# A change to a kernel

A Trainium2 kernel in raw Bass. Each change is traced through the code before it is run; then its result is given, and at the end why.

## The inputs

From the reference program:

~~~python
kernel_name = 'mk_gnn_preln_d2_gnn_r32_62fa8a'
~~~

The reference program's inputs, by name, type and shape:

~~~text
x: float32 [1250, 128]
src: int32 [20000]
dst: int32 [20000]
edge_attr_4: float32 [20000, 4]
L0_gnn_W: float32 [128, 128]
L0_gnn_b_W: float32 [128]
L0_gnn_a_src: float32 [128]
L0_gnn_a_dst: float32 [128]
L0_gnn_a_b: float32 [1]
L0_gnn_res_W: float32 [128, 128]
L0_gnn_res_b: float32 [128]
L0_gnn_Wi: float32 [384, 128]
L0_gnn_Wh_g: float32 [384, 128]
L0_gnn_bi: float32 [384]
L0_gnn_bh: float32 [384]
L1_gnn_W_edge: float32 [4, 128, 128]
L1_gnn_b_edge: float32 [4, 128]
L1_gnn_W_ih: float32 [384, 128]
L1_gnn_W_hh: float32 [384, 128]
L1_gnn_b_ih: float32 [384]
L1_gnn_b_hh: float32 [384]
~~~

## The kernel

This version passes the check below. Parts that the changes do not touch are left out, as marked.

~~~python
from contextlib import ExitStack
from collections import namedtuple
from itertools import accumulate, groupby
import numpy as np
import concourse.bass as bass
from concourse import mybir
ALU = mybir.AluOpType
ACT = mybir.ActivationFunctionType
AX = mybir.AxisListType
F32 = mybir.dt.float32
F16 = mybir.dt.float16
BF16 = mybir.dt.bfloat16
# ... lines 13 to 15 left out
P = 128
# ... lines 17 to 20 left out
NT = -(-N // P)
NP = NT * P
# ... lines 23 to 34 left out
WIN = 64
SUB = WIN // 2
NW = NP // WIN
# ... lines 38 to 42 left out
CELLS = NT * WIN
# ... lines 44 to 50 left out
CHUNKS = ((0, 256), (256, 256), (512, 192), (704, 192), (896, 192), (1088, N - 1088))
NC1 = len(CHUNKS)
NG = NC1 // 2
RARE = 4
NSLOT = 26
SLOT_0 = ET - NSLOT
RARE_SPANS = ((0, 16), (13, NSLOT))
# ... lines 58 to 63 left out
SLOPE = 0.2
RISE = 1.0 - SLOPE
# ... lines 66 to 72 left out
B_W, A_SRC, A_DST, B_RES, B_GI, B_GH, B_IH, B_HH, B_EDGE, NB = 0, 1, 2, 3, 4, 7, 10, 13, 16, 20
def build(nc, x, src, dst, attr, W, b_W, a_src, a_dst, a_b, res_W, res_b, Wi, Wh_g, bi, bh,
          W_edge, b_edge, W_ih, W_hh, b_ih, b_hh, out):
    with ExitStack() as ctx:
        def sb(name, shape, dt):
            return ctx.enter_context(nc.sbuf_tensor(name, shape, dt))
# ... lines 79 to 84 left out
        ident = sb("ident", [P, P], F32)
        diff = sb("diff", [P, P], F32)
        ones = sb("ones", [P, P], F32)
# ... lines 88 to 96 left out
        ident16 = sb("ident16", [P, P], F16)
        a_rows = sb("a_rows", [P, P], F32)
# ... lines 99 to 101 left out
        def carve(shape, dt, size):
            lo, n = used[0], size * int(np.prod(shape))
# ... lines 104 to 143 left out
        count = tallies[:, 0:2 * NT * P].bitcast(F32)
        excess = tallies[:, 2 * NT * P:3 * NT * P]
        probT = tallies[:, 3 * NT * P:5 * NT * P].bitcast(F32)
        count_sum = sb("count_sum", [P, NT], F32)
        excess_sum = sb("excess_sum", [P, NT], F32)
        nibbles = sb("nibbles", [P, 2, NT, NP], U16)
        A8 = nibbles[:].rearrange("p a i n -> p (a i n)").bitcast(F8).rearrange(
# ... lines 151 to 153 left out
        uu = cell_f[:, 6 * CH:7 * CH]
        aS = sb("aS", [P, 2, CH], F32)
        rz = sb("rz", [P, 2, 2, CH], F32)
        dd = sb("dd", [P, CH], F32)
# ... lines 158 to 164 stand in the diff
        logit_col = sb("logit_col", [P, 1], F32)
        lmax_col = sb("lmax_col", [P, 1], F32)
        shift_col = sb("shift_col", [P, 1], F32)
        lane_no = exp_b[:, 0:P * LANE_PART // 2].bitcast(F16).rearrange("p (l k) -> p l k", l=P)
        denom = sb("denom", [P, 1], F32)
        denom_r = sb("denom_r", [P, 1], F32)
        s_dst = sb("s_dst", [P, NT], F32)
        s_lift = sb("s_lift", [P, NT], F32)
        s_src = sb("s_src", [P, NT], F32)
        s_up = sb("s_up", [P, NT], F32)
        s_gain = sb("s_gain", [P, NT], F32)
# ... lines 176 to 182 stand in the diff
        xn = sb("xn", [P, NT, P], F32)
        hn = sb("hn", [P, NT, P], F32)
        hT = sb("hT", [P, NP], F32)
        w_gat = sb("w_gat", [P, P + 2], F32)
        b_cols = sb("b_cols", [P, P], F32)
        b_diag = sb("b_diag", [P, P], F32)
        proj = sb("proj", [P, 4], F32)
        dst_bias = sb("dst_bias", [P, 1], F32)
        Wh = sb("Wh", [P, NT, P + 1], F32)
        attn = sb("attn", [P, NT, P], F32)
        biasT = probT
        h1 = sb("h1", [P, NP], F32)
# ... lines 195 to 208 left out
        sums = spare[:, 0:2 * TYPES * NP].bitcast(F32).rearrange("p (t n) -> p t n", t=TYPES)
        lane_slot = spare[:, 2 * TYPES * NP:2 * TYPES * NP + SLOW * P].bitcast(BF16).rearrange(
            "p (u l) -> p u l", u=SLOW)
        at = 2 * TYPES * NP + SLOW * P
# ... lines 213 to 224 left out
        slot_i = [b[:, q * NSLOT:(q + 1) * NSLOT].bitcast(I32) for b, n in ((diff, 4), (b_cols, 3)) for q in range(n)]
# ... lines 226 to 233 left out
        big = ps("big", [P, 4, 512])
        small = ps("small", [P, 4, 512])
        psA, psB, psC, psD = (small[:, q] for q in range(4))
        smallf = small[:].rearrange("p b c -> p (b c)")
        bigf = big[:].rearrange("p b c -> p (b c)")
        L = sems("ld_", "attr src dst x w0 w1 w2 w3 w4 w5 w6 bias ab out")
# ... lines 240 to 246 stand in the diff
        G = sems("g_", "a_ps aS gates rz z uu vv n dd ee h turn")
        T = sems("t_", "ps full hi lo")
        X = sems("x_", "ps sum stats mv var rstd norm hn hT_ps hT")
# ... lines 250 to 252 left out
        Z = sems("z_", "plain flat lift bent start weights cells slot pair window counts sums kept biased zero nodes nodes_sb taken")
        table_rows = [nc.dram_tensor(f"messages_{q}", (TYPES * NP, 2 * P), F16) for q in range(2)]
# ... lines 255 to 257 left out
        def there(n):
            return not isinstance(n, int) or 0 <= n < NT
        def later(n, k=1):
            return not isinstance(n, int) or n >= k
# ... lines 262 to 268 left out
        def window_hots(j, starts):
            for b, first in enumerate(starts):
                before = HOTS_BEFORE[2 * j + b]
                for lo in range(0, TILES[2 * j + b], 2):
                    tiles = [nc.s_assert_within(first + u, 0, ETP - 1, skip_runtime_bounds_check_because=
                                                "a start plus its tiles ends within ETP")
                             for u in range(lo, min(lo + 2, TILES[2 * j + b]))]
                    yield b, before + lo, tiles
# ... lines 277 to 289 left out
            return max(c for c in range(NC1) if CHUNKS[c][0] <= last)
        def gather_bank(s, c):
            lo = start(1, c) - start(1, c // 2 * 2)
# ... lines 293 to 298 stand in the diff
            sp.wait_ge(C.pads, 4)
            for v, t, s in ((dst, dst_r, L.dst), (src, src_r, L.src)):
                sp.dma_start(t[:, 0], v[0:P * P].rearrange("(k e) -> k e", e=P)).then_inc(s, 16)
# ... lines 302 to 314 left out
            def message_rows(s):
                for i in range(NT):
                    sp.wait_ge(T.lo, NT * s + i + 1)
# ... lines 318 to 336 left out
        def _(pool):
# ... lines 338 to 345 left out
            g.iota(base_w[:], pattern=[[CELLS, NW]], base=0, channel_multiplier=0, **kw).then_inc(C.iota, 1)
# ... lines 347 to 352 left out
            g.memset(ones[:], 1.0).then_inc(C.const, 1)
            g.memset(Wh[:, :, P:P + 1], 1.0).then_inc(C.const, 1)
# ... lines 355 to 368 left out
            g.tensor_tensor(edge_sq[:], edge_sq[:], edge_b[:], ALU.add).then_inc(E1.link, 1)
            pool.wait_ge(E1.link, 2)
            g.tensor_tensor(edge_q[:, 0:2], edge_sq[:, 0:2], edge_sq[:, 2:4], ALU.add).then_inc(E1.link, 1)
            pool.wait_ge(E1.link, 3)
            g.tensor_tensor(edge_q[:, 2:3], edge_q[:, 0:1], edge_q[:, 1:2], ALU.add).then_inc(E1.link, 1)
            pool.wait_ge(E1.link, 4)
            g.tensor_scalar(edge_q[:, 2:3], edge_q[:, 2:3], 1e-30, None, ALU.add).then_inc(E1.link, 1)
            pool.wait_ge(E1.link, 5)
            g.tensor_tensor(edge_q[:, 3:4], edge_q[:, 2:3], power[:, 0:1], ALU.pow).then_inc(E1.bound, 1)
            pool.wait_ge(E1.scale, 1)
            g.tensor_tensor(edge_b[:], be, edge_up[:, 0:1].to_broadcast([P, TYPES]), ALU.mult).then_inc(E1.bias, 1)
# ... lines 380 to 416 left out
        def _(act):
            a = nc.scalar
            a.dma_start(wn[:, W_GAT], W).then_inc(L.w0, 16)
            a.dma_start(brow[B_W:B_W + 1], b_W.rearrange("(a d) -> a d", a=1)).then_inc(L.bias, 16)
            a.dma_start(brow[A_SRC:A_SRC + 1], a_src.rearrange("(a d) -> a d", a=1)).then_inc(L.bias, 16)
            a.dma_start(brow[A_DST:A_DST + 1], a_dst.rearrange("(a d) -> a d", a=1)).then_inc(L.bias, 16)
            a.dma_start(brow[B_RES:B_RES + 1], res_b.rearrange("(a d) -> a d", a=1)).then_inc(L.bias, 16)
            for v, at in ((bi, B_GI), (bh, B_GH), (b_ih, B_IH), (b_hh, B_HH)):
                a.dma_start(brow[at:at + 3], v.rearrange("(a d) -> a d", d=P)).then_inc(L.bias, 16)
            a.dma_start(ab_col[:], a_b.rearrange("(a b) -> a b", a=1).to_broadcast([P, 1])).then_inc(L.ab, 16)
            a.dma_start(wn[:, W_RES], res_W).then_inc(L.w1, 16)
            a.dma_start(brow[B_EDGE:B_EDGE + TYPES], b_edge).then_inc(L.bias, 16)
# ... lines 429 to 436 left out
            a.copy(fields[:, 2], psD[:, 0:ETP]).then_inc(S0.fields, 1)
            a.copy(fields[:, 1], psC[:, 0:ETP]).then_inc(S0.fields, 1)
            def layernorm_relu(tiles):
                for i in tiles:
                    last = a.activation(hn[:, i], xn[:, i], ACT.Relu, bias=nmr[:, i:i + 1],
                                        scale=rstd[:, i:i + 1])
                return last
            def evac(J, half):
# ... lines 445 to 448 left out
                a.copy(o.rearrange("p i (b d) -> p b i d", b=2),
                       big[:, 2 * half:2 * half + 2, 0:HALF].rearrange("p b (i d) -> p b i d", d=SUB)
                       ).then_inc(K.evac, 1)
            def window_cells(j):
                a.activation(cell_w[:, j % CELL_SETS], fields[:, 2], ACT.Copy,
                             bias=-float(CELLS * j)).then_inc(K.cellw, 1)
            def counts_out(n, total=None):
                act.wait_ge(K.countT, n + 1)
                if later(n):
                    act.wait_ge(K.probs, n)
                a.activation(count[:], smallf[:, 0:NP], ACT.Copy, accum_out=total).then_inc(K.counted, 1)
            def excesses(n):
                act.wait_ge(K.counted, n + 1)
                if n > 0:
                    act.wait_ge(K.excess, n)
                a.activation(excess[:], count[:], ACT.Relu, bias=few[:, 0:1],
                             accum_out=excess_sum[:, n:n + 1]).then_inc(K.excess, 1)
            def slow_absences(J):
                act.wait_ge(K.countT, NT + J + 1)
                act.wait_ge(K.exps, J)
                a.activation(absent[:], smallf[:, 0:NP], ACT.Relu, bias=far[:, 0:1], scale=-FAR).then_inc(K.absent, 1)
            def slow_exponentials(J):
                act.wait_ge(Z.bent, J + 1)
                act.wait_ge(K.shift, J + 1)
                act.wait_ge(K.probT, NT + J)
                a.activation(exp_a[:], bent[:], ACT.Exp, bias=shift_col[:, 0:1]).then_inc(K.exps, 1)
            def probs_out(n):
                act.wait_ge(K.probT, n + 1)
                if later(n):
                    act.wait_ge(K.agg, n)
                a.copy(probT[:], smallf[:, 0:NP]).then_inc(K.probsb, 1)
            def attn_out(n, J):
                act.wait_ge(K.recip, n + 1)
                a.activation(attn[:, bass.ds(J, 1)].rearrange("p a d -> p (a d)"), psD[:, 0:P], ACT.Copy,
                             scale=denom_r[:, 0:1]).then_inc(K.attn, 1)
            def turn(J):
                if there(J - 1):
                    evac(J - 1, 1)
# ... lines 487 to 495 stand in the diff
                    window_cells(2 * J + 4)
# ... lines 497 to 502 stand in the diff
            a.copy(bcol[:], psA[:, 2 * P:2 * P + NB]).then_inc(S0.bias_sb, 1)
            act.wait_ge(C.const, 5)
            act.wait_ge(S0.bias_sb, 1)
            a.activation(b_cols[:], ones[:], ACT.Copy, scale=bcol[:, B_W:B_W + 1]).then_inc(S0.b_cols, 1)
            act.wait_ge(C.ident, 1)
            a.activation(b_diag[:], ident[:], ACT.Copy, scale=bcol[:, B_W:B_W + 1]).then_inc(S0.b_diag, 1)
            act.wait_ge(S0.proj_ps, 1)
            a.copy(proj[:], psA[:, 0:4]).then_inc(S0.proj, 1)
            act.wait_ge(S0.proj, 1)
            act.wait_ge(L.ab, 16)
# ... lines 513 to 519 stand in the diff
            act.wait_ge(S0.norm, 1)
            layernorm_relu(range(NT)).then_inc(S0.hn, 1)
            act.wait_ge(S0.h_T, 1)
            a.copy(hT[:], smallf[:, 0:NP]).then_inc(S0.h_sb, 1)
# ... lines 524 to 526 left out
            act.wait_ge(S0.Wh_ps, 1)
            act.wait_ge(S0.folded, 1)
            tiles3 = small[:, 0:3, 0:3 * (P + 2)].rearrange("p b (i o) -> p b i o", o=P + 2)
            a.copy(Wh[:, 0:9, 0:P].rearrange("p (b i) o -> p b i o", b=3), tiles3[:, :, :, 0:P])
            a.copy(Wh[:, 9, 0:P], psD[:, 0:P]).then_inc(S0.Wh, 1)
            a.activation(s_dst[:, 0:9].rearrange("p (b i) -> p b i", b=3), tiles3[:, :, :, P], ACT.Identity,
                         bias=dst_bias[:, 0:1])
            a.activation(s_dst[:, 9:10], psD[:, P:P + 1], ACT.Identity, bias=dst_bias[:, 0:1])
            a.activation(s_src[:, 0:9].rearrange("p (b i) -> p b i", b=3), tiles3[:, :, :, P + 1], ACT.Identity,
                         bias=proj[:, 2:3])
            a.activation(s_src[:, 9:10], psD[:, P + 1:P + 2], ACT.Identity, bias=proj[:, 2:3]).then_inc(S0.s_dst, 1)
            act.wait_ge(L.w6, 16)
            for t in range(TYPES):
                last = a.activation(squares[:, t], wn[:, W_EDGE + t], ACT.Square, accum_out=edge_sq[:, t:t + 1])
            last.then_inc(E1.sq, 1)
            turn(0)
# ... lines 543 to 551 stand in the diff
                last = a.activation(Wh[:, i], Wh[:, i], ACT.Copy, scale=s_gain[:, i:i + 1])
            last.then_inc(S0.gained, 1)
            act.wait_ge(E1.scale, 1)
            a.activation(wn[:, W_EDGE:NWT], wn[:, W_EDGE:NWT], ACT.Copy, scale=edge_up[:, 0:1]).then_inc(E1.wide, 1)
            act.wait_ge(E1.bias, 1)
            for t in range(TYPES):
                last = a.activation(spread[:, t], ident[:], ACT.Copy, scale=edge_b[:, t:t + 1])
            last.then_inc(E1.spread, 1)
            act.wait_ge(E1.w_T, 1)
            a.copy(wT[:, W_EDGE:NWT], psD.rearrange("p (t o) -> p t o", o=P)).then_inc(E1.w_sb, 1)
            turn(2)
            act.wait_ge(E1.rows_ps, 1)
            a.copy(edge_rows[:], psD).then_inc(E1.rows, 1)
            for J in range(3, NT):
                turn(J)
            def attention_in(g, c):
# ... lines 568 to 570 left out
                a.activation(aS[:, g % 2], big[:, c % 2, 0:CH], ACT.Identity,
                             bias=bcol[:, B_RES:B_RES + 1]).then_inc(G.aS, 1)
            def cell_gates(layer, g, q, k, w, first=False):
# ... lines 574 to 577 left out
                a.activation(rz[:, q, 0, 0:w], bank_rz[:, 0:w], ACT.Tanh, bias=gb[:, layer, 0:1], scale=0.5)
                a.activation(hnb[:, q, 0:w], bank_n[:, CH:CH + w], ACT.Identity, bias=gb[:, layer, 3:4],
                             scale=0.5).then_inc(G.rz, 1)
                a.activation(rz[:, q, 1, 0:w], bank_rz[:, CH:CH + w], ACT.Tanh, bias=gb[:, layer, 1:2],
                             scale=0.5).then_inc(G.z, 1)
# ... lines 583 to 589 left out
            def first_new(c):
                cell_new(c, c % 2, CH, c < 2)
            def second_norm(y, c):
                act.wait_ge(X.norm, y + 1)
                for i in (2 * c, 2 * c + 1):
                    last = a.activation(hn[:, i], x1[:, i], ACT.Relu, bias=nmr[:, i:i + 1], scale=rstd[:, i:i + 1])
                last.then_inc(X.hn, 1)
            def second_h(y, c):
                act.wait_ge(X.hT_ps, y + 1)
                a.copy(h1[:, c * CH:(c + 1) * CH], big[:, c % 2, 0:CH]).then_inc(X.hT, 1)
            def split_hi(s, i):
# ... lines 601 to 625 stand in the diff
            attention_in(3, 3)
            second_norm(1, 1)
            first_gates(3)
            first_new(3)
# ... lines 630 to 633 left out
            first_new(4)
# ... lines 635 to 662 left out
            def slow_step(s, parity):
                with act.Fori(0, NT) as J:
                    with act.Fori(0, TYPES) as t:
# ... lines 666 to 669 left out
                        a.copy(o[:, bass.ds(t * NP + J * P, P)], psB[:, 0:P]).then_inc(Z.kept, 1)
# ... lines 671 to 673 left out
                    cell_new(NCH * (s + 2) + c, q, CH)
                act.wait_ge(Z.nodes, s + 1)
                a.copy(hn[:], bigf[:, 0:NP].rearrange("p (i d) -> p i d", d=P)).then_inc(Z.nodes_sb, 1)
# ... lines 677 to 682 stand in the diff
                for i in range(NT):
                    last = a.activation(Wh[:, i], Wh[:, i], ACT.Copy, scale=s_gain[:, i:i + 1])
                last.then_inc(Z.plain, 1)
                a.activation(s_flat[:], s_rows[:], ACT.Copy, scale=SLOPE).then_inc(Z.flat, 1)
                with act.Fori(0, NT) as J:
# ... lines 688 to 691 left out
                    probs_out(NT + J)
                    attn_out(NT + J, J)
# ... lines 694 to 706 left out
        def _(dve):
# ... lines 708 to 714 left out
            v.tensor_scalar(ident[:], diff[:], 0.0, None, ALU.is_equal).then_inc(C.ident, 1)
            v.tensor_scalar(ident16[:], diff[:], 0.0, UNIT, ALU.is_equal, ALU.mult).then_inc(C.ident16, 1)
# ... lines 717 to 748 left out
            v.scalar_tensor_tensor(fields_r[:, 1], notb[:, 2], float(BASE ** 3 - BASE ** 2), fields_r[:, 1],
                                   ALU.mult, ALU.add).then_inc(S0.rows, 1)
# ... lines 751 to 757 left out
            def edge_scales():
# ... lines 759 to 762 left out
                v.tensor_scalar(down, up, -1.0, float(263 << 23), ALU.mult, ALU.add).then_inc(E1.scale, 1)
            dve.wait_ge(S0.stats, 1)
            v.tensor_scalar(var_e[:], mv[:, :, 1], EPS, None, ALU.add).then_inc(S0.var, 1)
# ... lines 766 to 793 left out
            def gate_biases():
                dve.wait_ge(S0.bias_sb, 1)
                for l, (gi, gh) in enumerate(((B_GI, B_GH), (B_IH, B_HH))):
                    link(v.tensor_tensor(gb[:, l, 0:2], bcol[:, gi:gi + 2], bcol[:, gh:gh + 2], ALU.add))
# ... lines 798 to 811 left out
            def read_digits(n):
                dve.wait_ge(K.evac, 2 * n + 2)
                pk = packed.rearrange("p (i d) -> p i d", i=NT)
                v.tensor_scalar(nibbles[:, 0, :, n * P:(n + 1) * P], pk, LOW_NIBBLES, None, ALU.bitwise_and)
                v.tensor_scalar(nibbles[:, 1, :, n * P:(n + 1) * P], pk, 4, LOW_NIBBLES,
                                ALU.logical_shift_right, ALU.bitwise_and).then_inc(K.digits, 1)
# ... lines 818 to 828 stand in the diff
                v.tensor_tensor_reduce(masked[:], s_rows[:], absent[:], 1.0, LOWEST, ALU.subtract, ALU.max,
                                       top_col[:, 0:1]).then_inc(K.rowmax, 1)
                dve.wait_ge(K.rowmax, J + 1)
                sd = s_dst[:, bass.ds(J, 1)]
                v.scalar_tensor_tensor(bent[:], masked[:], s_lift[:, bass.ds(J, 1)], s_flat[:], ALU.add,
                                       ALU.max).then_inc(Z.bent, 1)
                v.scalar_tensor_tensor(logit_col[:], top_col[:], s_low[:, 0:1], sd, ALU.max, ALU.add).then_inc(K.logit, 1)
                dve.wait_ge(K.logit, J + 1)
                v.scalar_tensor_tensor(lmax_col[:], logit_col[:], SLOPE, logit_col[:], ALU.mult,
# ... lines 838 to 840 left out
                v.scalar_tensor_tensor(shift_col[:], sd, SLOPE, lmax_col[:], ALU.mult,
                                       ALU.subtract).then_inc(K.shift, 1)
            def slow_weigh(J):
                dve.wait_ge(K.exps, J + 1)
                dve.wait_ge(K.counted, NT + J + 1)
                v.scalar_tensor_tensor(exp_a[:], exp_a[:], CEIL, count[:], ALU.min, ALU.mult).then_inc(K.probs, 1)
            def reciprocals(n):
                dve.wait_ge(K.agg, n + 1)
                v.tensor_scalar(denom[:], psD[:, P:P + 1], 1e-30, None, ALU.max).then_inc(K.denom, 1)
                dve.wait_ge(K.denom, n + 1)
                if later(n):
                    dve.wait_ge(K.attn, n)
                v.reciprocal(denom_r[:], denom[:]).then_inc(K.recip, 1)
# ... lines 854 to 869 stand in the diff
                turn(J)
                if J == 0:
                    gate_biases()
# ... lines 873 to 883 stand in the diff
            def totals():
                dve.wait_ge(K.counted, NT)
                dve.wait_ge(K.excess, NT)
                v.tensor_scalar(verdict[:, 2:3], rare_up[:, 0, 0:1], float(SLOT_0 + RARE_SPANS[0][1]), None, ALU.is_gt)
                for q, (lo, _) in enumerate(RARE_SPANS):
                    v.tensor_scalar(verdict[:, 3 + q:4 + q], rare_up[:, 1, q:q + 1], 2.0 * P - (SLOT_0 + lo), None,
                                    ALU.is_gt)
                v.tensor_reduce(total[:, 0:1], count_sum[:], AX.X, ALU.add)
                link(v.tensor_reduce(total[:, 1:2], excess_sum[:], AX.X, ALU.add))
                v.scalar_tensor_tensor(total[:, 1:2], s_top[:], -SLOPE * SPREAD, total[:, 1:2], ALU.is_lt,
                                       ALU.add).then_inc(V.total, 1)
# ... lines 895 to 900 left out
            def cell_front(layer, g, q, k, w, first=False):
# ... lines 902 to 904 left out
                v.scalar_tensor_tensor(uu[:, 0:w], rz[:, q, 0, 0:w], 1.0, hnb[:, q, 0:w], ALU.add,
# ... lines 906 to 909 left out
                v.scalar_tensor_tensor(vv[:, q, 0:w], cell_banks(layer, k)[1][:, 0:w], gb[:, layer, 2:3], uu[:, 0:w],
                                       ALU.add, ALU.add).then_inc(G.vv, 1)
            def cell_back(layer, lo, g, q, w):
                h = (hT, h1)[layer]
                cs = slice(lo, lo + w)
# ... lines 915 to 921 left out
                v.scalar_tensor_tensor(h1[:, cs], ee[:, 0:w], 0.5, nn[:, q, 0:w], ALU.mult,
                                       ALU.add).then_inc(G.h, 1)
# ... lines 924 to 927 left out
            def layer_sum(y, c):
                i = slice(2 * c, 2 * c + 2)
                dve.wait_ge(X.ps, y + 1)
                v.tensor_tensor(x1[:, i], xn[:, i], nodes_bank(c).rearrange("p (i d) -> p i d", d=P),
                                ALU.add).then_inc(X.sum, 1)
# ... lines 933 to 936 left out
            def variances(y, c):
# ... lines 938 to 943 left out
                v.tensor_scalar(var_e[:, i], mv[:, i, 1], EPS, None, ALU.add).then_inc(X.var, 1)
# ... lines 945 to 948 left out
            def features_in(s, i):
                n = NT * s + i
                dve.wait_ge(T.ps, n + 1)
                if n >= 2:
                    dve.wait_ge(T.lo, n - 1)
                v.tensor_tensor(full[:, i % 2], big[:, i % 2], edge_rows[:], ALU.add).then_inc(T.full, 1)
            def split_lo(s, i):
                dve.wait_ge(T.hi, NT * s + i + 1)
                v.tensor_tensor(m16[s % 2][:, i, :, 1], full[:, i % 2].rearrange("p (t o) -> p t o", t=TYPES),
                                m16[s % 2][:, i, :, 0], ALU.subtract).then_inc(T.lo, 1)
            def rare_slots():
                dve.wait_ge(S0.s_rows, 1)
# ... lines 961 to 964 left out
                v.tensor_scalar(slot_fields[:, 0], slot_fields[:, 0], -KIND_0 / TYPES, None, ALU.add)
# ... lines 966 to 970 left out
                v.scalar_tensor_tensor(slot_f[:, 0], window, -float(NT), tile, ALU.mult, ALU.add)
                link(v.scalar_tensor_tensor(slot_f[:, 1], window, float(SUB), lane, ALU.mult, ALU.add))
                v.scalar_tensor_tensor(slot_f[:, 0], slot_f[:, 0], float(P), slot_fields[:, 0], ALU.mult, ALU.add)
                for q, (lo, end) in enumerate(RARE_SPANS):
                    last = v.tensor_scalar(slot_dst[:, HOTS_AT[q] + lo:HOTS_AT[q] + end], slot_f[:, 1, lo:end],
                                           -float(CHUNKS[RARE + q][0]), None, ALU.add)
                link(last)
                v.scalar_tensor_tensor(slot_row, slot_f[:, 0], float(TYPES), kind, ALU.mult, ALU.add).then_inc(M.index, 1)
            def rare_hots(q):
                lo, end = RARE_SPANS[q]
                for u in range(HOTS_AT[q] + lo, HOTS_AT[q] + end):
                    last = v.tensor_scalar(slot_hot[:, u], iota[:, 0:RARE_W], slot_dst[:, u:u + 1], 1.0 / UNIT,
# ... lines 983 to 999 stand in the diff
            features_in(0, 0)
            variances(1, 1)
            features_in(0, 1)
# ... lines 1003 to 1038 left out
            def slow_hots(n, kind):
                dve.wait_ge(Z.cells, n + 1)
                dve.sem_inc(Z.taken, 1)
# ... lines 1042 to 1051 left out
            def outputs(c):
                dve.wait_ge(F.ps, c + 1)
                v.tensor_tensor(xn[:, 2 * c:2 * c + 2], x1[:, 2 * c:2 * c + 2],
                                big[:, c % 2, 0:CH].rearrange("p (i d) -> p i d", d=P), ALU.add).then_inc(F.out, 1)
# ... lines 1056 to 1115 left out
            def slow_messages_in(c, g, q):
                dve.wait_ge(G.a_ps, g + 1)
                dve.wait_ge(G.gates, g - 1)
                v.scalar_tensor_tensor(aS[:, q], psA[:, 0:CH], edge_down[:, 1:2], biasT[:, c * CH:(c + 1) * CH],
                                       ALU.mult, ALU.add).then_inc(G.aS, 1)
            def slow_step(s, parity):
# ... lines 1122 to 1124 left out
                dve.sem_inc(Z.taken, 1)
                with dve.Fori(0, NT) as J:
                    with dve.Fori(0, TYPES) as t:
# ... lines 1128 to 1131 left out
                        v.scalar_tensor_tensor(biasT[:, bass.ts(J, P)], psB[:, P:2 * P],
                                               bcol[:, bass.ds(B_EDGE + t, 1)], biasT[:, bass.ts(J, P)],
                                               ALU.mult, ALU.add).then_inc(Z.biased, 1)
# ... lines 1135 to 1142 left out
            with dve.If(flag):
# ... lines 1144 to 1148 left out
                v.memset(by_type[:, TYPES * ETP:], 1.0).then_inc(Z.weights, 1)
                dve.wait_ge(Z.weights, 1)
                v.tensor_scalar(s_lift[:], s_dst[:], RISE, None, ALU.mult).then_inc(Z.lift, 1)
                dve.wait_ge(Z.lift, 1)
                dve.wait_ge(Z.flat, 1)
                v.tensor_reduce(s_low[:], s_rows[:], AX.X, ALU.min).then_inc(Z.lift, 1)
# ... lines 1155 to 1175 left out
        def _(pe):
            t_ = nc.tensor
            mm = t_.matmul
            pe.wait_ge(C.ident, 1)
# ... lines 1180 to 1189 left out
            t_.transpose(psB[0:1, 0:2 * NS], best80[:], ident[0:2 * NS, 0:2 * NS]).then_inc(S0.best_T, 1)
# ... lines 1191 to 1196 left out
            def spans():
                for lo in range(0, NP, 512):
                    yield lo, min(NP, lo + 512)
            pe.wait_ge(L.bias, 16 * 9)
            pe.wait_ge(L.w0, 16)
            pe.wait_ge(L.w1, 16)
            for m in range(2):
                t_.transpose(psA[:, m * P:(m + 1) * P], wn[:, m], ident[:])
            t_.transpose(psA[:, 2 * P:2 * P + NB], brow[:], ident[0:NB, 0:NB]).then_inc(S0.w_T, 1)
            for s in (L.w2, L.w3, L.w4, L.w5):
                pe.wait_ge(s, 16)
            for k in range(3):
                for m in range(4):
                    last = t_.transpose(big[:, k, m * P:(m + 1) * P], wn[:, 2 + 4 * k + m], ident[:])
                last.then_inc(S0.w_T, 1)
            pe.wait_ge(S0.bias_sb, 1)
            pe.wait_ge(S0.b_cols, 1)
            mm(psA[:, 0:2], wn[:, W_GAT], bcol[:, A_SRC:A_DST + 1], start=True, stop=True, skip_group_check=True)
            mm(psA[:, 2:4], b_cols[:], bcol[:, A_SRC:A_DST + 1], start=True, stop=True,
               skip_group_check=True).then_inc(S0.proj_ps, 1)
            pe.wait_ge(S0.table, 1)
            pe.wait_ge(S0.fields, 2)
            pe.wait_ge(S0.proj, 1)
            pe.wait_ge(S0.hn, 1)
            for i in range(NT):
                last = t_.transpose(smallf[:, i * P:(i + 1) * P], hn[:, i], ident[:])
            last.then_inc(S0.h_T, 1)
            pe.wait_ge(S0.h_sb, 1)
            pe.wait_ge(S0.folded, 1)
            pe.wait_ge(S0.b_diag, 1)
            for i in range(NT):
                o = small[:, i // 3, i % 3 * (P + 2):(i % 3 + 1) * (P + 2)]
                mm(o, hT[:, i * P:(i + 1) * P], w_gat[:], start=True, stop=False, skip_group_check=True)
                last = mm(o[:, 0:P], ones[:], b_diag[:], start=False, stop=True, skip_group_check=True)
            last.then_inc(S0.Wh_ps, 1)
            def score_rows():
                pe.wait_ge(S0.Wh, 1)
                pe.wait_ge(S0.s_dst, 1)
# ... lines 1235 to 1240 stand in the diff
                for b, before, tiles in window_hots(j, starts):
                    end = before + len(tiles)
                    pe.wait_ge(K.pair, end)
                    for q, tile in enumerate(tiles):
                        u = before + q - HOTS_BEFORE[2 * j + b]
                        last = mm(big[:, 2 * half + b, 0:HALF],
                                  lane_hot[:, :, bass.ds(tile, 1)].rearrange("p l a -> p (l a)"),
                                  half_hot[:, (before + q) % RING], start=(u == 0),
                                  stop=(u == TILES[2 * j + b] - 1), skip_group_check=True)
# ... lines 1250 to 1279 stand in the diff
                pe.wait_ge(E1.wide, 1)
                for t in range(TYPES):
                    last = t_.transpose(psD[:, t * P:(t + 1) * P], wn[:, W_EDGE + t], ident[:])
                last.then_inc(E1.w_T, 1)
            def edge_biases():
                pe.wait_ge(E1.w_sb, 1)
                pe.wait_ge(E1.spread, 1)
                mm(psD, ones[:], spread.rearrange("p t o -> p (t o)"), start=True, stop=True).then_inc(E1.rows_ps, 1)
            def turn(J):
                if there(J):
                    lower, upper = tile_ranges(pe, J)
                    window(2 * J, 0, lower)
                if J == 0:
# ... lines 1293 to 1304 stand in the diff
            for J in range(NT):
                turn(J)
                if J == 1:
                    edge_weights()
                if J == 2:
# ... lines 1310 to 1315 stand in the diff
                bank_rz, bank_n = cell_banks(layer, k)
                mm(bank_n[:, CH:CH + w], wT[:, wh + 2], h, start=True, stop=True, skip_group_check=True)
                mm(bank_rz[:, 0:w], wT[:, wh], h, start=True, stop=False, skip_group_check=True)
                mm(bank_rz[:, CH:CH + w], wT[:, wh + 1], h, start=False, stop=False, skip_group_check=True)
            def gates_x(layer, g, c, k, q):
# ... lines 1321 to 1324 left out
                mm(bank_rz[:, 0:w], wT[:, wx], a, start=False, stop=True, skip_group_check=True)
                mm(bank_n[:, 0:w], wT[:, wx + 2], a, start=True, stop=True, skip_group_check=True)
                mm(bank_rz[:, CH:CH + w], wT[:, wx + 1], a, start=False, stop=True,
# ... lines 1328 to 1331 left out
            def residual(c, attended):
                pe.wait_ge(K.attn, attended)
                mm(big[:, c % 2, 0:CH], wT[:, W_RES], hT[:, c * CH:(c + 1) * CH], start=True, stop=False,
                   skip_group_check=True)
                for i in range(2):
                    last = mm(big[:, c % 2, i * P:(i + 1) * P], attn[:, 2 * c + i], ident[:], start=False, stop=(i == 1),
                              skip_group_check=True)
                last.then_inc(G.a_ps, 1)
            def nodes_turn(g, c):
                pe.wait_ge(G.h, g + 1)
                for i in range(2):
                    last = t_.transpose(nodes_bank(c)[:, i * P:(i + 1) * P],
                                        h1[:, c * CH + i * P:c * CH + (i + 1) * P], ident[:])
                last.then_inc(X.ps, 1)
            def hidden_turn(y, c):
                pe.wait_ge(X.hn, y + 1)
                for i in range(2):
                    last = t_.transpose(big[:, c % 2, i * P:(i + 1) * P], hn[:, 2 * c + i], ident[:])
                last.then_inc(X.hT_ps, 1)
            def features(s, i):
                if s == 0:
                    pe.wait_ge(X.hT, i // 2 + 1)
# ... lines 1354 to 1362 left out
            def gather(s, p, tiles):
                lo, w = start(1, 2 * p), width(1, 2 * p) + width(1, 2 * p + 1)
# ... lines 1365 to 1367 left out
                for i in tiles:
                    pe.wait_ge(T.lo, NT * s + i + 1)
                    for part in range(2):
                        for t in range(TYPES):
                            last = mm(bank[:, 0:w], m16[s % 2][:, i, t, part],
                                      A8[:, t % 2, i, lo:lo + w, t // 2],
# ... lines 1374 to 1379 left out
            def rare_gather(s, q):
                if q == 0:
                    bank_free(s, RARE // 2)
                lo, end = RARE_SPANS[q]
# ... lines 1384 to 1388 left out
                for u in range(lo, end):
                    for part in range(2):
                        last = mm(gather_bank(s, RARE + q), rows16[:, u, part],
                                  slot_hot[:, HOTS_AT[q] + u, 0:width(1, RARE + q)],
                                  start=(u == lo and part == 0), stop=(u == end - 1 and part == 1),
                                  skip_group_check=True)
                last.then_inc(G.a_ps, 1)
            def dense_rare(s):
                bank_free(s, RARE // 2)
                for i in range(NT):
                    pe.wait_ge(T.lo, NT * s + i + 1)
                    for part in range(2):
                        for t in range(TYPES):
                            lo, w = CHUNKS[RARE]
                            last = mm(gather_bank(s, RARE), m16[s % 2][:, i, t, part],
                                      A8[:, t % 2, i, lo:lo + w, t // 2],
                                      start=(i == 0 and part == 0 and t == 0),
                                      stop=(i == NT - 1 and part == 1 and t == TYPES - 1), skip_group_check=True)
                last.then_inc(G.a_ps, 1)
            residual(0, 2)
# ... lines 1409 to 1427 stand in the diff
            hidden_turn(0, 0)
            features(0, 0)
            pe.wait_ge(X.sum, 2)
# ... lines 1431 to 1439 left out
            mm(psA[:, 0:2], ones[:], total[:], start=True, stop=True,
# ... lines 1441 to 1471 left out
            pe.sem_inc(G.turn, 1)
# ... lines 1473 to 1490 left out
            def slow_count_turn(n, J):
                pe.wait_ge(Z.counts, J + 2)
                pe.wait_ge(K.probsb, n)
# ... lines 1494 to 1549 left out
            def slow_step(s, parity):
                with pe.Fori(0, NT) as J:
                    with pe.Fori(0, TYPES) as t:
# ... lines 1553 to 1559 left out
                        for i in range(NT):
                            last = mm(psB[:, P:2 * P], ones[:], count32[:, i * P:(i + 1) * P],
# ... lines 1562 to 1565 left out
                for c in range(NCH):
# ... lines 1567 to 1569 left out
                    for t in range(TYPES):
                        last = mm(psA[:, 0:CH], wT[:, W_EDGE + t], sums[:, t, c * CH:(c + 1) * CH], start=(t == 0),
# ... lines 1572 to 1575 left out
                for i in range(NT):
                    last = t_.transpose(bigf[:, i * P:(i + 1) * P], h1[:, i * P:(i + 1) * P], ident[:])
                last.then_inc(Z.nodes, 1)
                pe.wait_ge(Z.nodes_sb, s + 1)
                pe.sem_inc(G.turn, 1)
            def slow_gates(layer, g, c, k, q):
                wx, wh = ((W_GI, W_GH), (W_IH, W_HH))[layer]
                h = (hT, h1)[layer][:, c * CH:(c + 1) * CH]
# ... lines 1584 to 1586 left out
                mm(nh, wT[:, wh + 2], h, start=True, stop=True, **kw)
                mm(r, wT[:, wh], h, start=True, stop=False, **kw)
                mm(z, wT[:, wh + 1], h, start=False, stop=False, **kw)
                pe.wait_ge(G.aS, g + 1)
                mm(nx, wT[:, wx + 2], aS[:, q], start=True, stop=True, **kw)
                mm(r, wT[:, wx], aS[:, q], start=False, stop=True, **kw)
                mm(z, wT[:, wx + 1], aS[:, q], start=False, stop=True, **kw).then_inc(G.gates, 1)
# ... lines 1594 to 1599 stand in the diff
                pe.wait_ge(X.hT, NCH)
                pe.wait_ge(G.h, NCH)
                pe.sem_inc(Z.slot, SLOW)
                pe.sem_inc(Z.window, 1)
                pe.sem_inc(Z.counts, 1)
                pe.sem_inc(Z.biased, 1)
                pe.wait_ge(Z.plain, 1)
                with pe.Fori(0, NT) as J:
                    slow_window(J)
                    slow_count_turn(NT + J, J)
                    prob_turn(NT + J, NT + J + 1)
                    aggregate(NT + J)
                for c in range(NCH):
                    pe.wait_ge(X.hT, NCH + c)
# ... lines 1614 to 1617 left out
                pe.wait_ge(X.hT, 2 * NCH)
# ... lines 1619 to 1646 left out
~~~

## The check

Each version is built for the chip and then run in the instruction-level simulator with its race detector on. The run must end, and the outputs must be finite and agree with the reference within bounds. A version can fail by a data race, a semaphore race, a deadlock, NaN or inf, wrong values, a read of memory that it has not written, or a refusal by the build. The simulator fills memory that was never written with NaN and refuses most reads of bytes that still belong to an earlier tile. The race detector takes semaphore waits and drains, with what follows from them, as order. Queue order serves between TensorE's matmuls and transposes, except in the row-tile case below; on another engine it does not order a compute instruction's write after an earlier compute instruction's read, whatever the distance. It also counts as data races, when nothing orders them, two engines on one PSUM bank and 32-partition quadrant, reads included; two matmuls from different row tiles of one tiling mode into one bank and quadrant; and two Pool instructions in which different Q7 cores both read or both write the same 16 partitions, the cores being counted from each operand's start partition. A wait on an engine's compute instruction covers its earlier compute instructions. Most reads of SBUF or PSUM bytes last written under another tensor's name are refused, padding included.

## Change 1, to the kernel above

~~~diff
--- before.py
+++ after.py
@@ -158,7 +158,7 @@
         ee = sb("ee", [P, CH], F32)
         scores = sb("scores", [P, 4, NT * P], F32)
         absent, s_rows, exp_a, exp_b = (scores[:, q] for q in range(4))
-        rise = absent
+        fall = absent
         masked = absent
         bent = absent
         top_col = sb("top_col", [P, 1], F32)
@@ -176,7 +176,7 @@
         s_top = sb("s_top", [P, 1], F32)
         s_peak = sb("s_peak", [P, 1], F32)
         s_back = sb("s_back", [P, 1], F32)
-        floors = sb("floors", [P, NT], F32)
+        s_tall = sb("s_tall", [P, NT], F32)
         s_low = sb("s_low", [P, 1], F32)
         s_flat = exp_b
         ab_col = sb("ab_col", [P, 1], F32)
@@ -240,7 +240,7 @@
         C = sems("c_", "limits iota pads const ident ident16 free lane_no")
         S0 = sems("s0_", "chain lane_rows lanes_T lanes16 rows ranks ranks_T best best_T table fields_T fields b_diag "
                   "w_T w_sb bias_sb hn stats var rstd norm lanes "
-                  "h_T h_sb b_cols proj_ps proj folded Wh_ps Wh s_ps s_rows s_dst s_peak s_up s_fall s_gain gained")
+                  "h_T h_sb b_cols proj_ps proj folded Wh_ps Wh s_ps s_rows d_ps s_dst s_peak s_up bent fallen s_fall s_gain gained")
         E1 = sems("e_", "sq link bound scale bias wide w_T w_sb spread rows_ps rows")
         K = sems("k_", "cellw pair slot evac digits countT absent counted excess rowmax logit "
                  "lmax shift exps probs probT probsb agg denom recip attn")
@@ -293,6 +293,8 @@
             return (psD, psA)[(NG * s + c // 2) % 2][:, lo:lo + width(1, c)]
         def nodes_bank(c):
             return big[:, c, 0:CH] if c < 2 else psA[:, 0:CH]
+        def weights(n):
+            return exp_b if isinstance(n, int) and n % 2 else exp_a
         @block.sync
         def _(sp):
             rest = EFULL - P
@@ -487,9 +489,9 @@
                     if 2 * J + 3 < NW:
                         window_cells(2 * J + 3)
                 if there(J - 3):
-                    probs_out(J - 3)
-                if there(J - 4):
-                    attn_out(J - 4, J - 4)
+                    attn_out(J - 3, J - 3)
+                if J == 1:
+                    falls()
                 if there(J):
                     evac(J, 0)
                 if 2 * J + 4 < NW:
@@ -497,6 +499,13 @@
                 if there(J - 1):
                     counts_out(J - 1, count_sum[:, J - 1:J])
                     excesses(J - 1)
+            def falls():
+                act.wait_ge(S0.s_fall, 1)
+                act.wait_ge(S0.d_ps, 1)
+                a.activation(fall[:], smallf[:, 0:NP], ACT.Relu, bias=s_back[:, 0:1], scale=RISE).then_inc(S0.bent, 1)
+                a.activation(s_tall[:], s_up[:], ACT.Exp, scale=RISE / SLOPE)
+                act.wait_ge(S0.bent, 1)
+                a.activation(fall[:], fall[:], ACT.Exp, scale=-1.0).then_inc(S0.fallen, 1)
             act.wait_ge(S0.w_T, 1)
             a.copy(w_gat[:, 0:P], psA[:, 0:P])
             a.copy(wT[:, W_RES], psA[:, P:2 * P]).then_inc(S0.w_sb, 1)
@@ -513,7 +522,8 @@
             a.copy(w_gat[:, P:P + 1], proj[:, 1:2])
             a.copy(w_gat[:, P + 1:P + 2], proj[:, 0:1])
             a.activation(dst_bias[:], proj[:, 3:4], ACT.Identity, bias=ab_col[:, 0:1])
-            a.activation(a_rows[:], ones[:], ACT.Copy, scale=proj[:, 0:1]).then_inc(S0.folded, 1)
+            a.activation(a_rows[:], ones[:], ACT.Copy, scale=proj[:, 0:1])
+            a.activation(b_cols[:], ones[:], ACT.Copy, scale=proj[:, 1:2]).then_inc(S0.folded, 1)
             for k in range(3):
                 act.wait_ge(S0.w_T, 2 + k)
                 a.copy(wT[:, 2 + 4 * k:6 + 4 * k], big[:, k].rearrange("p (m o) -> p m o", o=P)).then_inc(S0.w_sb, 1)
@@ -543,9 +553,6 @@
             act.wait_ge(S0.s_ps, 1)
             a.activation(s_rows[:], smallf[:, 0:NP], ACT.Identity, bias=proj[:, 2:3]).then_inc(S0.s_rows, 1)
             turn(1)
-            act.wait_ge(S0.s_fall, 1)
-            a.activation(rise[:], s_rows[:], ACT.Exp, bias=s_back[:, 0:1], scale=RISE)
-            a.activation(floors[:], floors[:], ACT.Exp)
             a.activation(s_gain[:], s_up[:], ACT.Exp).then_inc(S0.s_gain, 1)
             act.wait_ge(S0.s_gain, 1)
             for i in range(NT):
@@ -601,25 +608,21 @@
                 act.wait_ge(T.full, NT * s + i + 1)
                 a.copy(m16[s % 2][:, i, :, 0], full[:, i % 2].rearrange("p (t o) -> p t o", t=TYPES)).then_inc(T.hi, 1)
             evac(NT - 1, 1)
-            probs_out(NT - 3)
-            attn_out(NT - 4, NT - 4)
+            attn_out(NT - 3, NT - 3)
             attention_in(0, 0)
             counts_out(NT - 1, count_sum[:, NT - 1:NT])
+            attn_out(NT - 2, NT - 2)
             first_gates(0)
-            attn_out(NT - 3, NT - 3)
-            probs_out(NT - 2)
+            excesses(NT - 1)
+            first_new(0)
             attention_in(1, 1)
-            first_new(0)
-            excesses(NT - 1)
-            attn_out(NT - 2, NT - 2)
-            probs_out(NT - 1)
+            attn_out(NT - 1, NT - 1)
             first_gates(1)
             attention_in(2, 2)
             first_new(1)
             second_norm(0, 0)
             first_gates(2)
             second_h(0, 0)
-            attn_out(NT - 1, NT - 1)
             first_new(2)
             split_hi(0, 0)
             split_hi(0, 1)
@@ -677,6 +680,7 @@
             act.wait_ge(V.general, 1)
             flag = act.value_load(general[0:1, 0:1], min_val=0, max_val=1)
             with act.If(flag):
+                act.sem_inc(K.probsb, NT)
                 act.wait_ge(Z.weights, 1)
                 a.activation(s_gain[:], s_up[:], ACT.Exp, scale=-1.0).then_inc(S0.s_gain, 1)
                 act.wait_ge(S0.s_gain, 2)
@@ -818,11 +822,13 @@
             def weigh(n):
                 dve.wait_ge(K.counted, n + 1)
                 if n == 0:
-                    dve.wait_ge(S0.s_gain, 1)
+                    dve.wait_ge(S0.fallen, 1)
                 if n >= 2:
-                    dve.wait_ge(K.probT, n - 1)
-                v.scalar_tensor_tensor((exp_a, exp_b)[n % 2], rise[:], floors[:, n:n + 1], count[:], ALU.max,
-                                       ALU.mult).then_inc(K.probs, 1)
+                    dve.wait_ge(K.agg, n - 1)
+                for i in range(NT):
+                    last = v.scalar_tensor_tensor(weights(n)[:, i * P:(i + 1) * P], fall[:, n * P:(n + 1) * P],
+                                                  s_tall[:, i:i + 1], count[:, i * P:(i + 1) * P], ALU.max, ALU.mult)
+                last.then_inc(K.probs, 1)
             def slow_row_max(J):
                 dve.wait_ge(K.absent, J + 1)
                 dve.sem_inc(Z.taken, 1)
@@ -854,16 +860,18 @@
             def turn(J):
                 if there(J):
                     one_hots(2 * J, ranges[J][0])
+                if J == 3:
+                    reciprocals(0)
                 if there(J - 1):
                     read_digits(J - 1)
+                if there(J - 2):
+                    weigh(J - 2)
                 if there(J):
                     one_hots(2 * J + 1, ranges[J][1])
                 if there(J + 1):
                     ranges[J + 1] = tile_ranges(dve, J + 1)
-                if there(J - 1):
-                    weigh(J - 1)
-                if there(J - 3):
-                    reciprocals(J - 3)
+                if J >= 3:
+                    reciprocals(J - 2)
             dve.wait_ge(S0.table, 1)
             ranges = {0: tile_ranges(dve, 0)}
             for J in range(NT):
@@ -873,11 +881,9 @@
                     dve.wait_ge(S0.s_rows, 1)
                     v.tensor_reduce(s_peak[:], s_rows[:], AX.X, ALU.max).then_inc(S0.s_peak, 1)
                     dve.wait_ge(S0.s_peak, 1)
-                    v.tensor_scalar(s_back[:], s_peak[:], -RISE, None, ALU.mult)
-                    v.tensor_scalar(floors[:], s_dst[:], s_peak[:, 0:1], -RISE, ALU.add, ALU.mult)
+                    v.tensor_scalar(s_back[:], s_peak[:], dst_bias[:, 0:1], RISE, ALU.add, ALU.mult)
                     link(v.tensor_scalar(s_up[:], s_src[:], s_peak[:, 0:1], SLOPE, ALU.subtract, ALU.mult))
                     link(v.tensor_reduce(s_top[:], s_up[:], AX.X, ALU.min))
-                    v.tensor_scalar(floors[:], floors[:], 0.0, None, ALU.min)
                     v.tensor_scalar(s_up[:], s_up[:], -SLOPE * SPREAD, None, ALU.max).then_inc(S0.s_fall, 1)
                 if J == 1:
                     edge_scales()
@@ -983,17 +989,17 @@
                                            ALU.is_equal, ALU.mult)
                 last.then_inc(M.hots, 1)
             read_digits(NT - 1)
-            reciprocals(NT - 3)
+            weigh(NT - 2)
+            reciprocals(NT - 2)
+            weigh(NT - 1)
             first_front(0)
-            weigh(NT - 1)
+            reciprocals(NT - 1)
             first_back(0)
-            reciprocals(NT - 2)
             layer_sum(0, 0)
             variances(0, 0)
             totals()
             first_front(1)
             second_norm(0, 0)
-            reciprocals(NT - 1)
             first_back(1)
             layer_sum(1, 1)
             first_front(2)
@@ -1235,6 +1241,11 @@
                 for lo, hi in spans():
                     last = mm(smallf[:, lo:hi], a_rows[:], hT[:, lo:hi], start=True, stop=True)
                 last.then_inc(S0.s_ps, 1)
+            def fall_rows():
+                pe.wait_ge(S0.s_rows, 1)
+                for lo, hi in spans():
+                    last = mm(smallf[:, lo:hi], b_cols[:], hT[:, lo:hi], start=True, stop=True)
+                last.then_inc(S0.d_ps, 1)
             def window(j, half, starts):
                 if later(j, 2):
                     pe.wait_ge(K.evac, j - 1)
@@ -1250,30 +1261,34 @@
                     last.then_inc(K.slot, len(tiles))
             def count_turn(n):
                 pe.wait_ge(K.digits, n + 1)
-                if n >= 2:
-                    pe.wait_ge(K.probsb, n - 1)
+                if n >= 1:
+                    pe.wait_ge(K.counted, n)
                 else:
-                    pe.wait_ge(S0.s_rows, 1)
-                for i in range(NT):
+                    pe.wait_ge(S0.bent, 1)
+                for lo, hi in spans():
                     for q in range(TYPES):
-                        last = mm(smallf[:, i * P:(i + 1) * P], A8[:, q // 2, i, n * P:(n + 1) * P, q % 2], ident16[:],
+                        last = mm(smallf[:, lo:hi], ident16[:],
+                                  A8[:, q // 2, lo // P:hi // P, n * P:(n + 1) * P, q % 2],
                                   start=(q == 0), stop=(q == TYPES - 1), skip_group_check=True)
                 last.then_inc(K.countT, 1)
             def prob_turn(n, counted):
                 pe.wait_ge(K.probs, n + 1)
-                if not isinstance(n, int):
-                    pe.wait_ge(K.absent, counted - NT)
+                pe.wait_ge(K.absent, counted - NT)
                 pe.wait_ge(K.counted, counted)
-                e = exp_b if isinstance(n, int) and n % 2 else exp_a
                 for i in range(NT):
-                    last = t_.transpose(smallf[:, i * P:(i + 1) * P], e[:, i * P:(i + 1) * P], ident[:])
+                    last = t_.transpose(smallf[:, i * P:(i + 1) * P], exp_a[:, i * P:(i + 1) * P], ident[:])
                 last.then_inc(K.probT, 1)
             def aggregate(n):
-                pe.wait_ge(K.probsb, n + 1)
+                fast = isinstance(n, int)
+                if fast:
+                    pe.wait_ge(K.probs, n + 1)
+                else:
+                    pe.wait_ge(K.probsb, n + 1)
                 if later(n):
                     pe.wait_ge(K.attn, n)
+                w = weights(n) if fast else probT
                 for i in range(NT):
-                    last = mm(psD[:, 0:P + 1], probT[:, i * P:(i + 1) * P], Wh[:, i], start=(i == 0),
+                    last = mm(psD[:, 0:P + 1], w[:, i * P:(i + 1) * P], Wh[:, i], start=(i == 0),
                               stop=(i == NT - 1), skip_group_check=True)
                 last.then_inc(K.agg, 1)
             def edge_weights():
@@ -1293,12 +1308,12 @@
                     score_rows()
                 if there(J - 1):
                     count_turn(J - 1)
-                if there(J - 3):
-                    aggregate(J - 3)
+                if J >= 3:
+                    aggregate(J - 2)
                 if there(J):
                     window(2 * J + 1, 1, upper)
-                if there(J - 2):
-                    prob_turn(J - 2, min(J, NT))
+                if J == 0:
+                    fall_rows()
             pe.wait_ge(S0.lanes, 1)
             pe.wait_ge(C.ident16, 1)
             pe.wait_ge(S0.w_sb, 4)
@@ -1310,6 +1325,7 @@
                     edge_biases()
                     pe.wait_ge(E1.rows, 1)
                     pe.wait_ge(S0.gained, 1)
+                    aggregate(0)
             def gates_h(layer, g, c, k):
                 h = (hT, h1)[layer][:, start(layer, c):start(layer, c) + width(layer, c)]
                 wh, w = (W_GH, W_HH)[layer], width(layer, c)
@@ -1409,19 +1425,17 @@
             pe.wait_ge(K.evac, NW)
             gates_h(0, 0, 0, 0)
             count_turn(NT - 1)
-            aggregate(NT - 3)
+            aggregate(NT - 2)
             gates_x(0, 0, 0, 0, 0)
-            prob_turn(NT - 2, NT)
             residual(1, 4)
             cell_free(0)
             gates_h(0, 1, 1, 1)
-            aggregate(NT - 2)
-            prob_turn(NT - 1, NT)
+            aggregate(NT - 1)
             gates_x(0, 1, 1, 1, 1)
             nodes_turn(0, 0)
             pe.wait_ge(X.sum, 1)
             residual(2, 6)
-            aggregate(NT - 1)
+            pe.wait_ge(K.counted, NT)
             gates_h(0, 2, 2, 2)
             gates_x(0, 2, 2, 2, 0)
             nodes_turn(1, 1)
@@ -1594,6 +1608,7 @@
             pe.wait_ge(V.general, 1)
             flag = pe.value_load(general[0:1, 0:1], min_val=0, max_val=1)
             with pe.If(flag):
+                pe.sem_inc(K.probT, NT)
                 pe.wait_ge(T.lo, NT)
                 mm(psA[:, 0:2], zero16[:, 0:P], zero16[:, 0:2], start=True, stop=True,
                    skip_group_check=True).then_inc(Z.start, 1)
~~~

### Trace

1. The diff, in order.
   - `rise` becomes `fall` (same `absent` = `scores[:,0]`); `floors` becomes `s_tall`, same size.
   - S0 gains `d_ps`, `bent`, `fallen`. A helper `weights(n)` picks `exp_a`/`exp_b`.
   - ACT: `turn` drops `probs_out`, moves `attn_out` to J-3 and adds `falls()` at J=1. `b_cols` is rewritten before `S0.folded`. The old exponentials go, the tail is reordered, and the slow branch adds `sem_inc(K.probsb, NT)`.
   - DVE: `weigh` becomes ten instructions per tile and moves to J-2. `reciprocals` moves, `s_back` has a new formula, and the tail is reordered.
   - PE: new `fall_rows`; `count_turn` swaps operands; `prob_turn` is slow only; `aggregate` reads the weights directly and moves earlier; the tail is reordered; the slow branch adds `sem_inc(K.probT, NT)`.

2. Does the arithmetic hold? With z = s+d, leaky gives exp(.2z)·max(exp(.8z),1). `Wh` carries the source factor exp(.2(s-peak)), and any destination factor cancels in the denominator. New: `s_back` = .8(peak+dst_bias), so `fall` = exp(-relu(.8(d+peak))), and `s_tall` = exp(.8(s-peak)) because `s_up` holds .2(s-peak) and the scale is RISE/SLOPE = 4. For d+peak>0 the product is max(exp(-.8(d+peak)), exp(.8(s-peak))), which is the target divided by exp(.8(d+peak)). For d+peak≤0, z≤0 and both sides are 1. The values match.

3. Orientation of `count_turn`. Spans 0:512, 512:1024, 1024:1280 give A8 tiles 0:4, 4:8, 8:10. Stationary `ident16`, moving `A8[p, i, dst]`, so out[src, i*128+dst] = UNIT·A8. Each span is one bank of `smallf` (0, 1, 2), with at most 512 columns and one start per bank. An F16 stationary with an F8 moving operand is the pairing `gather` uses. The operand is [P,4,128] with inner step 2 into a flat 512 columns; element counts agree. `weigh` multiplies `count[:, i*P:]` by the larger of `s_tall[:, i]` (source) and `fall[:, n*P:]` (destination). `aggregate` takes w[src,dst] as the stationary, giving out[dst]. Consistent.

4. `b_cols`: is the second write ordered? ACT has waited `S0.proj_ps`, so PE's first read is finished. `fall_rows` waits `S0.s_rows`, a later ACT instruction, which covers the write. Does the `slot_i` alias (`b_cols`) overwrite it before `d_ps`? The printed DVE loop does not call `rare_slots`, which is defined after it; by then DVE has waited `K.counted`, which follows `countT`, `bent` and `d_ps`. Some of the slot lines are left out, but no printed line contradicts this.

5. `falls()`. The first Relu waits `s_fall` (covering `s_back`) and `d_ps`. The in-place Exp waits `bent`. `s_tall` is written between them, so `fallen` covers it. PE's `count_turn(0)` waits `bent` before it rewrites banks 0-2, so no bank is shared. `dst_bias` in DVE's `s_back` was written by ACT before `s_rows`, which DVE waits on. A pointer scalar with an immediate is legal, as the Trainium skill allows on VectorE.

6. Could the start deadlock? ACT runs turn(0), then `s_rows`, then turn(1): `evac(0,1)`, `falls`. `d_ps` needs PE's turn(0) tail, after window(1), which needs `one_hots(1)` from DVE's turn(0). `s_fall` comes from DVE after turn(0), needing only `s_rows`. No cycle.

7. `count` is single-buffered. `counts_out(n)` waits `K.probs` n, so `weigh(n-1)` has read it. But `excesses(n-1)` also reads `count` on ACT, and ACT queue order does not protect a later write. The old order came through `probs_out`, now gone; is there another? `countT` n+1 follows `K.digits` n+1, which follows `K.evac` 2n+2, i.e. `evac(n,1)`. That stands in ACT's turn n+1, after `excesses(n-1)`. For n=9, `evac(9,1)` follows turn(9)'s `excesses(8)`. A wait on it covers the earlier read, so the order survives.

8. PSUM and weight reuse. `count_turn(n)` waits `K.counted` n, so the bank reads have ended. `weigh(n)` waits `K.agg` n-1, which is `aggregate(n-2)`, the last reader of the same buffer. `aggregate(n)` waits `K.probs` n+1 and `K.attn` n, so psD and its weights are ready. `aggregate(0)` follows waits on `E1.rows` and `S0.gained`, so psD and `Wh` are free and scaled.

9. Coverage of indices. `aggregate`: 0 after turn 2, 1 to 7 in turns 3 to 9, then 8 and 9. `weigh`: 0 to 7 in turns 2 to 9, then 8 and 9. `reciprocals`: 0 and 1 in turn 3, up to 7 in turn 9, then 8 and 9. `attn_out`: 0 to 6 in turns 3 to 9, then 7, 8, 9. Each index occurs once.

10. Middle trip, turn 3. DVE `reciprocals(0)` waits agg 1; PE reaches it after turn(2) with probs 1 from DVE turn 2 and `E1.rows` from ACT after turn(2). ACT `attn_out(0)` then gets recip 1, PE `aggregate(1)` gets probs 2 and attn 1, and `reciprocals(1)` comes after `one_hots(7)`, so window(7) is not blocked. The turn moves forward.

11. Tail. PE: `count_turn(9)` needs digits 10 and counted 9; `aggregate(8)` needs probs 9 and attn 8. ACT supplies `attn_out(7)`, `attention_in(0,0)`, `counts_out(9)` (countT 10, probs 9), `attn_out(8)` (recip 9), `first_gates(0)`, `excesses(9)`, `first_new(0)`. DVE supplies `weigh(8)`, `reciprocals(8)`, `weigh(9)` (counted 10, agg 8), `first_front(0)`. So `cell_free(0)` can clear before `aggregate(9)`, which needs probs 10 and attn 9. DVE's `reciprocals(9)` then gets agg 10, `first_back(0)` raises `G.h`, and `nodes_turn(0,0)` continues. `attention_in(1,1)` after `first_new(0)` needs `residual(1,4)`, which PE issued before. No cycle shows; the body of `cell_free` is left out.

12. `gates_h(0,2,2,2)` formerly followed `aggregate(9)`, whose `probsb` wait freed the small banks. Now `pe.wait_ge(K.counted, NT)` does it: `counts_out(9)` is the last fast reader of banks 0-2.

13. Slow branch. `probsb` and `probT` no longer climb in the fast part, so `sem_inc(…, NT)` restores the base of 10 on the engines that own them. `slow_exponentials(0)` waits `probT` 10; ACT has already waited `countT` 11, which covers PE's reads of `exp_a`. `s_flat` overwrites `exp_b` after `attn_out(9)`, hence after agg 10.

14. Weighing. No fault is certain. The riskiest new access is the rewrite of `count` after `excesses` has read it, closed by `dve.wait_ge(K.evac, 2 * n + 2)` in `read_digits`. Residual doubt lies in the three-dimensional moving operand and in left-out waits. The forecast is a pass.

Verdict before the run: it passes the check (chance of passing: 80 in 100).

### Result

The version failed with a data race.

~~~text
PsumBankConflict: PSUM bank conflict (core 0): PE WRITE(big) and the earlier Activation READ(big) both use PSUM bank 0, partitions 0-31, and nothing orders them: the earlier instruction is Activation instruction #138 and engine PE is only synchronized with Activation instructions through #137.
Prior Instruction I-859 : ACT TensorCopy wait:S[k_digits]>=9 out=[dt.uint16@digit_words_set:[[2560, 128], [32, 2], [128, 10], [1, 32]]] in=[dt.float32@big_set:[[2048, 128], [512, 2], [1, 320]]]  update:S[k_evac]++1
Current Instruction I-9440 :  PE Matmult wait:S[k_attn]>=2 out=[dt.float32@big_set:[[2048, 128], [1, 256]]] in=[dt.float32@hT_set:[[1280, 128], [1, 256]], dt.float32@wT_set+128:[[2304, 128], [1, 128]]] start_tensor_calc=True stop_tensor_calc=False tile_size=(128, 128) tile_position=(0, 0) 
~~~

## Trying a fix

The reader, Activation #138, takes 320 columns from each of two `big` banks after `K.digits` 9: it is `evac(9, 0)`, which raises `K.evac` to 19. The writer waits `K.attn` 2: it is `residual(0, 2)`, writing bank 0. Before the change, PE's turn 9 ended with `prob_turn(7, 9)`, whose wait for `K.counted` 9 covered `counts_out(8)`, which ACT queues behind `evac(9, 0)`. The change removed that call. What remains is too early: `window(19)` waits `K.evac` 18, and `aggregate(7)` waits `K.attn` 7, from `attn_out(6)`, just ahead of `evac(9, 0)`. `pe.wait_ge(K.evac, NW)` stands after the residual. A repair has to make PE wait for evacuation 19 first. `NW - 1` directly before the residual suffices, since evacuation 20 reads banks 2 and 3.

~~~diff
--- before.py
+++ after.py
@@ -1422,4 +1422,5 @@
                                       stop=(i == NT - 1 and part == 1 and t == TYPES - 1), skip_group_check=True)
                 last.then_inc(G.a_ps, 1)
+            pe.wait_ge(K.evac, NW - 1)
             residual(0, 2)
             pe.wait_ge(K.evac, NW)
~~~

`K.evac` 19 is raised by the very read in the message, so bank 0 is free when `residual(0, 2)` writes it. No cycle arises: `evac(9, 0)` needs window 18, already queued on PE, and `read_digits(8)`, which precede the residual. Bank 1 and the gates are covered by the following wait for `NW`. The remaining risk is the reordered tail, where the left-out bodies of `cell_free`, `bank_free` and the gate helpers could hide another lost order. Chance of passing: 83 in 100.

The patched version passed the check.

The run confirms that the wait for `K.evac` 19 orders `residual(0, 2)` after `evac(9, 0)`, and that no other fault stops the check. It was not run on a chip. The patch cures the fault: it waits for just the evacuation that reads banks 0 and 1, not for evacuation 20, and keeps the whole change. It gives up only the unsafe overlap of that read with the residual's write.

## Why change 1 failed

The deciding rule, one bank and quadrant for two unordered engines, is in the message and the check; the Trainium skill's page on PSUM also says that such an overlap raises `PSUM_COLLISION` and corrupts reads. Before the change, only the wait for `K.counted` 9 inside `prob_turn(7, 9)` ordered `residual(0, 2)` after `evac(9, 0)`, though that call itself never touched `big`. A run on a chip can be harmed when the two overlap or the matmul lands first; how often was not measured.

The trace in hindsight. No step visited `residual(0, 2)`, the first PE work after the turns. Step 8 is headed "PSUM and weight reuse" but of PSUM it tests only the `smallf` banks and psD, never `big`. Step 11 starts its tail at `count_turn(9)`, so it skips `residual(0, 2)`, the evacuation wait and `gates_h(0, 0, 0, 0)`. Step 1 notes that "`prob_turn` is slow only", yet no step lists all the waits that left with it. Step 12 replaces one lost wait, that of `aggregate(9)`, for the small banks alone, so its care did not reach `big`.

The printed lines were enough: the removed call's last-trip values and the place of `evac(J, 0)` in ACT's turn show the lost order, and the tail's own evacuation wait stands after the write. Step 14's "No fault is certain", its choice of the rewrite of `count` as the riskiest access and its forecast of a pass followed from that omission. The arithmetic of steps 2 and 3 and the reuse of `count` in step 7 agree with the printed code.

To carry over. When a call that waits on another engine is removed, list the waits that leave with it and find which later, unchanged accesses they ordered after that engine's accesses, including in buffers the call itself never touched. For a call in a loop, check the code after the loop against its last-trip wait values. Each such order that is still needed must have another path.
